# A change to a kernel

A Trainium2 kernel in raw Bass. Each change is traced through the code before it is run; then its result is given, and at the end why.

## The inputs

The reference program's inputs, by name, type and shape:

~~~text
r_x_dense: float32 [512, 13]
r_x_sparse: int32 [512, 26]
L0_rec_emb_tables: float32 [26, 12500, 32]
L0_rec_lin_tables: float32 [26, 12500]
L0_rec_W0: float32 [845, 1024]
L0_rec_b0: float32 [1024]
L0_rec_W1: float32 [1024, 512]
L0_rec_b1: float32 [512]
L0_rec_W2: float32 [512, 256]
L0_rec_b2: float32 [256]
L0_rec_Wout: float32 [256, 1]
L0_rec_bout: float32 [1]
~~~

## The kernel

This version passes the check below.

~~~python
from contextlib import ExitStack
import concourse.bass as bass
from concourse import mybir
ALU = mybir.AluOpType
ACT = mybir.ActivationFunctionType
AX = mybir.AxisListType
F32 = mybir.dt.float32
I32 = mybir.dt.int32
U8 = mybir.dt.uint8
P = 128
BLOCK = 32
BANK = 512
QUADS = 6
SLICES = QUADS + 1
TAIL_SLICE = QUADS
ORDER = [TAIL_SLICE] + list(range(QUADS))
BLOCKS = 16
RING = 4
QUARTERS = P // BLOCK
BY_ROW = ((4, 7), (4, 11), (4, 15))
LOADED = 8
BATCHES = len(BY_ROW) * P // LOADED
ACT_WEIGHTS = range(16, 18)
ACT_SINGLE = [range(18 + n, 19 + n) for n in range(10)]
SP_BATCHES = (range(0, 16), range(28, 48))
def gather_order():
    order = [(TAIL_SLICE, 0)]
    for b in range(BLOCKS):
        if b % 2 == 1 and b != BLOCKS - 1:
            order.append((TAIL_SLICE, b // 2 + 1))
        order += [(q, b) for q in range(QUADS) if (q, b) not in BY_ROW]
    return order
def deepfm(nc, table, slots, single_slots, w0, w1, w2, dense_t, columns, bias, out_weights, out):
    rows, ROW = table.shape
    D = ROW - 1
    BATCH = out.shape[0]
    EXTRA = dense_t.shape[0]
    IN, H1 = w0.shape
    H2, H3 = w2.shape
    PAIR = P // 2
    TAIL = PAIR + EXTRA
    FEATURES = (IN - EXTRA) // D
    VOCAB = rows // FEATURES
    PAIRS = BLOCKS // 2
    GATHERS = slots.shape[2]
    ROW_BYTES = 4 * ROW
    FIRST = 2 * QUADS + 2
    M1, M2, M3 = H1 // P, H2 // P, H3 // P
    assert BATCH == BLOCKS * BLOCK and D == BLOCK and QUADS * P + TAIL == IN and H3 == 2 * P
    BOUT, SEL = 0, 1
    COLUMNS = columns.shape[1]
    with ExitStack() as ctx:
        def sb(name, shape, dt=F32):
            return ctx.enter_context(nc.sbuf_tensor(name, shape, dt))
        def ps(name, shape):
            return ctx.enter_context(nc.psum_tensor(name, shape, F32))
        def sem(name):
            return ctx.enter_context(nc.semaphore(name))
        slot = sb("slot", [P, 2, GATHERS], I32)
        wrap = sb("wrap", [P, GATHERS])
        wrapped = sb("wrapped", [P, GATHERS])
        low = sb("low", [P, GATHERS])
        row_id = sb("row_id", [P, GATHERS], I32)
        single_slot = sb("single_slot", [BATCHES, 3, LOADED], I32)
        single_wrap = sb("single_wrap", [BATCHES, LOADED])
        single_wrapped = sb("single_wrapped", [BATCHES, LOADED])
        single_low = sb("single_low", [BATCHES, LOADED])
        first_byte = sb("first_byte", [BATCHES, LOADED], I32)
        quad_rows = sb("quad_rows", [P, QUADS, BLOCKS, ROW])
        pair_rows = sb("pair_rows", [P, PAIRS, ROW])
        x_t = sb("x_t", [P, SLICES, BATCH])
        w0_sb = sb("w0_sb", [P, SLICES, H1])
        w1_sb = sb("w1_sb", [P, M1, H2])
        w2_sb = sb("w2_sb", [P, M2, H3])
        col = sb("col", [P, COLUMNS])
        weight = sb("weight", [P, 1])
        warm = sb("warm", [1, 1])
        quad_squares = sb("quad_squares", [P, BLOCKS, QUADS, D])
        pair_squares = sb("pair_squares", [P, PAIRS, D])
        quad_sq = sb("quad_sq", [P, BLOCKS])
        pair_sq = sb("pair_sq", [P, PAIRS])
        quad_lin = sb("quad_lin", [P, BLOCKS])
        part = sb("part", [P, BLOCKS])
        pair_part = sb("pair_part", [P, PAIRS])
        emb_sum = sb("emb_sum", [P, BATCH])
        bias_row = sb("bias_row", [1, H2 + H3])
        one_row = sb("one_row", [1, BLOCK])
        out_weight = sb("out_weight", [P, H3 // QUARTERS])
        r1 = sb("r1", [P, BLOCKS, H1 // QUARTERS])
        r2 = sb("r2", [P, BLOCKS, H2 // QUARTERS])
        h1_t = sb("h1_t", [P, BLOCKS, M1, BLOCK])
        h2_t = sb("h2_t", [P, BLOCKS, M2, BLOCK])
        r3 = sb("r3", [P, BLOCKS, H3 // QUARTERS])
        dnn = sb("dnn", [P, BLOCKS])
        s_sq = sb("s_sq", [P, BATCH])
        probs = sb("probs", [1, BATCH])
        ps1 = ps("ps1", [P, M1 // 2, 2, BANK // 2])
        ps2 = ps("ps2", [P, M2 // 2, 2, BANK // 2])
        ps3 = ps("ps3", [P, M3, BANK // 2])
        ps_row = ps("ps_row", [P, BANK])
        slot_loaded = [sem(f"slot_loaded{n}") for n in range(2)]
        single_slot_loaded = sem("single_slot_loaded")
        single_step = sem("single_step")
        first_bytes_ready = sem("first_bytes_ready")
        row_landed = [sem(f"row_landed{n}") for n in range(len(BY_ROW))]
        col_loaded = sem("col_loaded")
        dense_loaded = sem("dense_loaded")
        w0_loaded = [sem(f"w0_loaded{k}") for k in range(SLICES)]
        w1_loaded = [sem(f"w1_loaded{k}") for k in range(2)]
        w2_loaded = sem("w2_loaded")
        warm_set = sem("warm_set")
        id_step = sem("id_step")
        ids_ready = sem("ids_ready")
        stored = sem("stored")
        weight_set = sem("weight_set")
        zeroed = sem("zeroed")
        one_set = sem("one_set")
        bias_loaded = sem("bias_loaded")
        out_weight_loaded = sem("out_weight_loaded")
        pair_gathered = [sem(f"pair_gathered{n}") for n in range(BLOCKS // 2)]
        gathered = [[sem(f"gathered{b}_{q}") for q in range(QUADS)] for b in range(RING)]
        x_ready = [sem(f"x_ready{b}") for b in range(BLOCKS)]
        l0_done = sem("l0_done")
        r1_ready = sem("r1_ready")
        h1_t_ready = sem("h1_t_ready")
        l1_done = sem("l1_done")
        r2_ready = sem("r2_ready")
        h2_t_ready = sem("h2_t_ready")
        l2_done = sem("l2_done")
        dnn_ready = sem("dnn_ready")
        emb_step = sem("emb_step")
        emb_ready = sem("emb_ready")
        squares_ready = sem("squares_ready")
        lin_ready = sem("lin_ready")
        pair_part_ready = sem("pair_part_ready")
        part_ready = sem("part_ready")
        part_full = sem("part_full")
        s_done = sem("s_done")
        s_sq_ready = sem("s_sq_ready")
        logit_done = sem("logit_done")
        probs_ready = sem("probs_ready")
        l0_out = [[ps1[:, 2 * n + half, 0, 0:P] for half in range(2)] for n in range(2)]
        l1_out = ps2[:, 0, 0, 0:H2 // QUARTERS]
        l2_out = ps2[:, 1, 0, 0:H3 // QUARTERS]
        s_out = ps3[0:BLOCK, 0, 0:D]
        row_out = ps_row[0:1, 0:BLOCK]
        cols = [slice(b * BLOCK, (b + 1) * BLOCK) for b in range(BLOCKS)]
        block = ctx.enter_context(nc.Block())
        table_bytes = table.rearrange("a b -> (a b)").bitcast(U8)
        def fetch_rows(queue, engine, batches):
            queue.wait_ge(first_bytes_ready, 1)
            for batch in batches:
                _, at = nc.values_load_multi_w_load_instructions(
                    first_byte[batch:batch + 1, :], engines=[engine], min_val=0, max_val=(rows - 1) * ROW_BYTES,
                    skip_runtime_bounds_check_because="VectorE has clamped these rows into the table")
                for single, byte in enumerate(at, batch * LOADED):
                    unit, p = divmod(single, P)
                    q, b = BY_ROW[unit]
                    queue.dma_start(quad_rows[p:p + 1, q, b, :].bitcast(U8),
                                    table_bytes[bass.ds(byte, ROW_BYTES)].rearrange("(a b) -> a b", a=1)
                                    ).then_inc(row_landed[unit], 16)
        @block.sync
        def _(sp):
            sp.dma_start(slot[:, :, 0:FIRST], slots[:, :, 0:FIRST]).then_inc(slot_loaded[0], 16)
            sp.dma_start(single_slot[:], single_slots).then_inc(single_slot_loaded, 16)
            sp.dma_start(slot[:, :, FIRST:GATHERS], slots[:, :, FIRST:GATHERS]).then_inc(slot_loaded[1], 16)
            for batches in SP_BATCHES:
                fetch_rows(sp, mybir.EngineType.SP, batches)
            whole = out.rearrange("(a b) -> a b", a=1)
            last = (BLOCKS - 1) * BLOCK
            sp.wait_ge(probs_ready, BLOCKS - 1)
            sp.dma_start(whole[:, 0:last], probs[:, 0:last]).then_inc(stored, 16)
            sp.wait_ge(probs_ready, BLOCKS)
            sp.dma_start(whole[:, last:], probs[:, last:]).then_inc(stored, 16)
            sp.wait_ge(stored, 32)
        @block.gpsimd
        def _(pool):
            def gather(done, dst, at):
                pool.indirect_dma_start(
                    out=dst, out_offset=None, in_=table,
                    in_offset=bass.IndirectOffsetOnAxis(ap=row_id[:, at:at + 1], axis=0),
                ).then_inc(done, 16)
            pool.wait_ge(ids_ready, 1)
            for at, (k, b) in enumerate(gather_order()):
                if at == FIRST:
                    pool.wait_ge(ids_ready, 2)
                if k == TAIL_SLICE:
                    gather(pair_gathered[b], pair_rows[:, b, :], at)
                else:
                    if k == 0 and b >= RING:
                        pool.wait_ge(x_ready[b - RING], SLICES)
                    gather(gathered[b % RING][k], quad_rows[:, k, b, :], at)
        @block.vector
        def _(dve):
            nc.vector.memset(warm[:], 0.0).then_inc(warm_set, 1)
            nc.vector.memset(weight[:], 0.5).then_inc(weight_set, 1)
            def row_ids(piece, some):
                raw, row0 = slot[:, 0, some], slot[:, 1, some]
                dve.wait_ge(slot_loaded[piece], 16)
                nc.vector.tensor_scalar(wrap[:, some], raw, 0.0, float(VOCAB), ALU.is_lt, ALU.mult
                                        ).then_inc(id_step, 1)
                nc.vector.scalar_tensor_tensor(low[:, some], raw, float(VOCAB - 1), row0, ALU.min, ALU.add
                                               ).then_inc(id_step, 1)
                dve.wait_ge(id_step, 3 * piece + 2)
                nc.vector.tensor_tensor(wrapped[:, some], wrap[:, some], low[:, some], ALU.add
                                        ).then_inc(id_step, 1)
                dve.wait_ge(id_step, 3 * piece + 3)
                nc.vector.tensor_tensor(row_id[:, some], wrapped[:, some], row0, ALU.max).then_inc(ids_ready, 1)
            row_ids(0, slice(0, FIRST))
            raw, row0, byte0 = (single_slot[:, n, :] for n in range(3))
            dve.wait_ge(single_slot_loaded, 16)
            nc.vector.tensor_scalar(single_wrap[:], raw, 0.0, float(VOCAB), ALU.is_lt, ALU.mult).then_inc(single_step, 1)
            nc.vector.scalar_tensor_tensor(single_low[:], raw, float(VOCAB - 1), row0, ALU.min, ALU.add
                                           ).then_inc(single_step, 1)
            dve.wait_ge(single_step, 2)
            nc.vector.tensor_tensor(single_wrapped[:], single_wrap[:], single_low[:], ALU.add).then_inc(single_step, 1)
            dve.wait_ge(single_step, 3)
            nc.vector.scalar_tensor_tensor(first_byte[:], single_wrapped[:], float(ROW_BYTES), byte0, ALU.mult, ALU.max
                                           ).then_inc(first_bytes_ready, 1)
            row_ids(1, slice(FIRST, GATHERS))
            nc.vector.memset(s_sq[:], 0.0).then_inc(zeroed, 1)
            nc.vector.memset(one_row[:], 1.0).then_inc(one_set, 1)
            def turn_quads(n, quads):
                for q in quads:
                    if (q, n) in BY_ROW:
                        dve.wait_ge(row_landed[BY_ROW.index((q, n))], P * 16)
                    else:
                        before = sum((q, b) not in BY_ROW for b in range(n % RING, n, RING))
                        dve.wait_ge(gathered[n % RING][q], before * 16 + 16)
                    nc.vector.transpose(x_t[:, q, cols[n]], quad_rows[:, q, n, 0:D]
                                        ).then_inc(x_ready[n], 1)
            def sum_block(n):
                half, pair = n % 2, n // 2
                rows_ = slice(half * PAIR, (half + 1) * PAIR)
                dve.wait_ge(x_ready[n], SLICES)
                nc.vector.tensor_reduce(emb_sum[:, cols[n]],
                                        x_t[:, 0:QUADS, cols[n]].rearrange("p q b -> p b q"),
                                        AX.X, ALU.add).then_inc(emb_step, 1)
                nc.vector.tensor_reduce(quad_lin[:, n:n + 1], quad_rows[:, :, n:n + 1, D].rearrange("p q n -> p n q"),
                                        AX.X, ALU.add).then_inc(lin_ready, 1)
                dve.wait_ge(emb_step, n + 1)
                nc.vector.tensor_tensor(emb_sum[0:PAIR, cols[n]], emb_sum[0:PAIR, cols[n]],
                                        x_t[0:PAIR, TAIL_SLICE, cols[n]], ALU.add).then_inc(emb_ready, 1)
                dve.wait_ge(lin_ready, n + 1)
                dve.wait_ge(squares_ready, n + 1)
                nc.vector.scalar_tensor_tensor(part[:, n:n + 1], quad_sq[:, n:n + 1], -0.5, quad_lin[:, n:n + 1],
                                               ALU.mult, ALU.add).then_inc(part_ready, 1)
                if half == 0:
                    nc.vector.scalar_tensor_tensor(pair_part[:, pair:pair + 1], pair_sq[:, pair:pair + 1], -0.5,
                                                   pair_rows[:, pair, D:D + 1], ALU.mult, ALU.add
                                                   ).then_inc(pair_part_ready, 1)
                dve.wait_ge(part_ready, n + 1)
                dve.wait_ge(pair_part_ready, n // 2 + 1)
                nc.vector.tensor_tensor(part[rows_, n:n + 1], part[rows_, n:n + 1], pair_part[rows_, pair:pair + 1],
                                        ALU.add).then_inc(part_full, 1)
            def turn_pair(n):
                dve.wait_ge(pair_gathered[n // 2], 16)
                for h in range(2):
                    nc.vector.transpose(x_t[0:PAIR, TAIL_SLICE, cols[n + h]],
                                        pair_rows[h * PAIR:(h + 1) * PAIR, n // 2, 0:D]
                                        ).then_inc(x_ready[n + h], 1)
            turn_pair(0)
            turn_quads(0, range(QUADS))
            dve.wait_ge(out_weight_loaded, 16)
            for n in range(BLOCKS):
                more = n + 1 < BLOCKS
                for part_ in range(2):
                    dve.wait_ge(l0_done, 2 * n + part_ + 1)
                    nc.vector.tensor_scalar(r1[:, n, part_ * P:(part_ + 1) * P], l0_out[n % 2][part_], 0.0, None,
                                            ALU.max).then_inc(r1_ready, 1)
                    dve.wait_ge(r1_ready, 2 * n + part_ + 1)
                    nc.vector.transpose(h1_t[:, n, part_ * M1 // 2:(part_ + 1) * M1 // 2, :],
                                        r1[:, n, part_ * P:(part_ + 1) * P].rearrange("p (c i) -> p c i", i=BLOCK)
                                        ).then_inc(h1_t_ready, 1)
                if more:
                    if n % 2 == 0 and n + 2 < BLOCKS:
                        turn_pair(n + 2)
                    turn_quads(n + 1, [0])
                sum_block(n)
                if more:
                    turn_quads(n + 1, [1])
                dve.wait_ge(l1_done, n + 1)
                nc.vector.tensor_scalar(r2[:, n, :], l1_out, 0.0, None, ALU.max).then_inc(r2_ready, 1)
                dve.wait_ge(r2_ready, n + 1)
                nc.vector.transpose(h2_t[:, n], r2[:, n, :].rearrange("p (c i) -> p c i", i=BLOCK)
                                    ).then_inc(h2_t_ready, 1)
                if more:
                    turn_quads(n + 1, [2])
                dve.wait_ge(l2_done, n + 1)
                nc.vector.scalar_tensor_tensor(r3[:, n, :], l2_out, 0.0, out_weight[:], ALU.max, ALU.mult,
                                               accum_out=dnn[:, n:n + 1]).then_inc(dnn_ready, 1)
                if more:
                    turn_quads(n + 1, [3, 4, 5])
        @block.tensor
        def _(pe):
            def quarter(weights, j):
                return weights.rearrange("p (c j i) -> p j c i", j=QUARTERS, i=BLOCK)[:, j]
            def in_quarter(ps_, j):
                return ps_[j * BLOCK:(j + 1) * BLOCK, :].rearrange("p (c i) -> p c i", i=BLOCK)
            def l0_slices(n, places):
                for i in places:
                    k = ORDER[i]
                    rows_ = TAIL if k == TAIL_SLICE else P
                    if n == 0:
                        pe.wait_ge(w0_loaded[k], 16)
                    pe.wait_ge(x_ready[n], i + 1)
                    for half in range(2):
                        some = slice(half * M1 // 2, (half + 1) * M1 // 2)
                        for j in range(QUARTERS):
                            mm = nc.tensor.matmul(in_quarter(l0_out[n % 2][half], j), x_t[0:rows_, k, cols[n]],
                                                  quarter(w0_sb[0:rows_, k, :], j)[:, some],
                                                  start=(i == 0), stop=(i == SLICES - 1), skip_group_check=True)
                        if i == SLICES - 1:
                            mm.then_inc(l0_done, 1)
            def l1_bias(n):
                for j in range(QUARTERS):
                    nc.tensor.matmul(in_quarter(l1_out, j), one_row[:], quarter(bias_row[:, 0:H2], j),
                                     start=True, stop=False, skip_group_check=True)
            def l1_all(n):
                for c in range(M1):
                    if c % (M1 // 2) == 0:
                        if n == 0:
                            pe.wait_ge(w1_loaded[c // (M1 // 2)], 16)
                        pe.wait_ge(h1_t_ready, 2 * n + c // (M1 // 2) + 1)
                    for j in range(QUARTERS):
                        mm = nc.tensor.matmul(in_quarter(l1_out, j), h1_t[:, n, c, :],
                                              quarter(w1_sb[:, c, :], j), start=False, stop=(c == M1 - 1),
                                              skip_group_check=True)
                mm.then_inc(l1_done, 1)
            def l2_all(n):
                for j in range(QUARTERS):
                    nc.tensor.matmul(in_quarter(l2_out, j), one_row[:], quarter(bias_row[:, H2:], j),
                                     start=True, stop=False, skip_group_check=True)
                if n == 0:
                    pe.wait_ge(w2_loaded, 16)
                pe.wait_ge(h2_t_ready, n + 1)
                for c in range(M2):
                    for j in range(QUARTERS):
                        mm = nc.tensor.matmul(in_quarter(l2_out, j), h2_t[:, n, c, :],
                                              quarter(w2_sb[:, c, :], j), start=False, stop=(c == M2 - 1),
                                              skip_group_check=True)
                mm.then_inc(l2_done, 1)
            def sum_features(n):
                pe.wait_ge(emb_ready, n + 1)
                nc.tensor.matmul(s_out, col[:, SEL:SEL + BLOCK], emb_sum[:, cols[n]], start=True, stop=True
                                 ).then_inc(s_done, 1)
            def logits(n):
                if n > 0:
                    pe.wait_ge(probs_ready, n)
                pe.wait_ge(part_full, n + 1)
                nc.tensor.matmul(row_out, part[:, n:n + 1], col[:, SEL:SEL + BLOCK],
                                 start=True, stop=False, skip_group_check=True)
                pe.wait_ge(s_sq_ready, n + 1)
                nc.tensor.matmul(row_out, weight[:], s_sq[:, cols[n]], start=False, stop=False,
                                 skip_group_check=True)
                pe.wait_ge(dnn_ready, n + 1)
                nc.tensor.matmul(row_out, dnn[:, n:n + 1], col[:, SEL:SEL + BLOCK],
                                 start=False, stop=True, skip_group_check=True).then_inc(logit_done, 1)
            pe.wait_ge(dense_loaded, 16)
            pe.wait_ge(col_loaded, 16)
            pe.wait_ge(weight_set, 1)
            pe.wait_ge(one_set, 1)
            pe.wait_ge(bias_loaded, 16)
            l0_slices(0, range(SLICES))
            for n in range(BLOCKS):
                more = n + 1 < BLOCKS
                l1_bias(n)
                if more:
                    l0_slices(n + 1, [0])
                l1_all(n)
                if more:
                    l0_slices(n + 1, [1, 2])
                sum_features(n)
                l2_all(n)
                if more:
                    l0_slices(n + 1, [3])
                logits(n)
                if more:
                    l0_slices(n + 1, [4, 5, 6])
        @block.scalar
        def _(act):
            act.wait_ge(slot_loaded[0], 16)
            act.dma_start(x_t[PAIR:TAIL, TAIL_SLICE, :], dense_t).then_inc(dense_loaded, 16)
            act.dma_start(w0_sb[0:TAIL, TAIL_SLICE, :], w0[QUADS * P:IN, :]).then_inc(w0_loaded[TAIL_SLICE], 16)
            act.dma_start(col[:], columns).then_inc(col_loaded, 16)
            for k in range(QUADS):
                act.dma_start(w0_sb[:, k, :], w0[k * P:k * P + P, :]).then_inc(w0_loaded[k], 16)
            act.dma_start(bias_row[:], bias).then_inc(bias_loaded, 16)
            act.dma_start(out_weight[:], out_weights).then_inc(out_weight_loaded, 16)
            fetch_rows(act, mybir.EngineType.Activation, ACT_WEIGHTS)
            w1_rows = w1.rearrange("(m p) n -> p m n", p=P)
            half = M1 // 2
            for n in range(2):
                act.dma_start(w1_sb[:, n * half:(n + 1) * half, :], w1_rows[:, n * half:(n + 1) * half, :]
                              ).then_inc(w1_loaded[n], 16)
            act.dma_start(w2_sb[:], w2.rearrange("(m p) n -> p m n", p=P)).then_inc(w2_loaded, 16)
            act.wait_ge(warm_set, 1)
            nc.scalar.activation(warm[:], warm[:], ACT.Sigmoid)
            act.wait_ge(col_loaded, 16)
            for n in range(BLOCKS):
                act.wait_ge(x_ready[n], SLICES)
                if n % 2 == 0:
                    nc.scalar.activation(pair_squares[:, n // 2, :], pair_rows[:, n // 2, 0:D], ACT.Square,
                                         accum_out=pair_sq[:, n // 2:n // 2 + 1])
                nc.scalar.activation(quad_squares[:, n], quad_rows[:, :, n, 0:D], ACT.Square,
                                     accum_out=quad_sq[:, n:n + 1]).then_inc(squares_ready, 1)
                if n < len(ACT_SINGLE):
                    fetch_rows(act, mybir.EngineType.Activation, ACT_SINGLE[n])
                act.wait_ge(zeroed, 1)
                act.wait_ge(s_done, n + 1)
                nc.scalar.activation(s_sq[0:BLOCK, cols[n]], s_out, ACT.Square).then_inc(s_sq_ready, 1)
                act.wait_ge(logit_done, n + 1)
                nc.scalar.activation(probs[:, cols[n]], row_out, ACT.Sigmoid,
                                     bias=col[0:1, BOUT:BOUT + 1]).then_inc(probs_ready, 1)
def kernel(r_x_dense, r_x_sparse, L0_rec_emb_tables, L0_rec_lin_tables, L0_rec_W0, L0_rec_b0,
           L0_rec_W1, L0_rec_b1, L0_rec_W2, L0_rec_b2, L0_rec_Wout, L0_rec_bout):
    import numpy as np
    import concourse.bacc as bacc
    from concourse.bass_utils import run_bass_kernel_spmd
    emb, lin = np.asarray(L0_rec_emb_tables), np.asarray(L0_rec_lin_tables)
    features, vocab, d = emb.shape
    batch = r_x_sparse.shape[0]
    per_quad = P // BLOCK
    blocks = batch // BLOCK
    table = np.concatenate([emb, lin[:, :, None]], axis=2).reshape(features * vocab, d + 1)
    def by_gather(x):
        x = x.reshape(blocks, BLOCK, features).transpose(0, 2, 1)
        columns = []
        for k, b in gather_order():
            if k == TAIL_SLICE:
                columns.append(x[2 * b:2 * b + 2, QUADS * per_quad:, :].reshape(P))
            else:
                columns.append(x[b, k * per_quad:(k + 1) * per_quad, :].reshape(P))
        return np.stack(columns, axis=1)
    first_row = np.broadcast_to(np.arange(0, features * vocab, vocab, dtype=np.int32), (batch, features))
    slots = np.stack([by_gather(np.asarray(r_x_sparse)), by_gather(first_row)], axis=1)
    def by_row(x):
        x = x.reshape(blocks, BLOCK, features).transpose(0, 2, 1)
        return np.concatenate([x[b, q * per_quad:(q + 1) * per_quad, :].reshape(P) for q, b in BY_ROW])
    row_bytes = 4 * (d + 1)
    single_slots = np.stack([by_row(np.asarray(r_x_sparse)).reshape(BATCHES, LOADED),
                             by_row(first_row).reshape(BATCHES, LOADED),
                             by_row(first_row * np.int32(row_bytes)).reshape(BATCHES, LOADED)], axis=1)
    bout = np.broadcast_to(np.asarray(L0_rec_bout).reshape(1, 1), (P, 1))
    sel = np.tile(np.eye(BLOCK, dtype=np.float32), (per_quad, per_quad))
    columns = np.concatenate([bout, sel], axis=1)
    dense = np.asarray(r_x_dense)
    arrays = {
        "table": table, "slots": slots, "single_slots": single_slots,
        "w0": np.concatenate([np.asarray(L0_rec_W0), np.asarray(L0_rec_b0)[None, :]], axis=0),
        "w1": np.asarray(L0_rec_W1), "w2": np.asarray(L0_rec_W2),
        "dense_t": np.concatenate([dense.T, np.ones((1, batch), dense.dtype)], axis=0), "columns": columns,
        "bias": np.concatenate([np.asarray(L0_rec_b1), np.asarray(L0_rec_b2)])[None, :],
        "out_weights": np.repeat(np.asarray(L0_rec_Wout).reshape(-1, per_quad, BLOCK).transpose(1, 0, 2).reshape(per_quad, -1),
                              BLOCK, axis=0),
    }
    arrays = {k: np.ascontiguousarray(a) for k, a in arrays.items()}
    nc = bacc.Bacc("TRN2", target_bir_lowering=False, num_devices=1)
    args = [nc.dram_tensor(k, a.shape, mybir.dt.from_np(a.dtype), kind="ExternalInput").ap()
            for k, a in arrays.items()]
    out = nc.dram_tensor("out", (batch,), F32, kind="ExternalOutput").ap()
    deepfm(nc, *args, out)
    r = run_bass_kernel_spmd(nc, [arrays], core_ids=[0])
    return r.results[0]["out"]
~~~

## The check

Each version is built for the chip and then run in the instruction-level simulator with its race detector on. The run must end, and the outputs must be finite and agree with the reference within bounds. A version can fail by a data race, a semaphore race, a deadlock, NaN or inf, wrong values, a read of memory that it has not written, or a refusal by the build. The simulator fills memory that was never written with NaN and refuses most reads of bytes that still belong to an earlier tile. The race detector takes semaphore waits and drains, with what follows from them, as order. Queue order serves between TensorE's matmuls and transposes, except in the row-tile case below; on another engine it does not order a compute instruction's write after an earlier compute instruction's read, whatever the distance. It also counts as data races, when nothing orders them, two engines on one PSUM bank and 32-partition quadrant, reads included; two matmuls from different row tiles of one tiling mode into one bank and quadrant; and two Pool instructions in which different Q7 cores both read or both write the same 16 partitions, the cores being counted from each operand's start partition. A wait on an engine's compute instruction covers its earlier compute instructions. Most reads of SBUF or PSUM bytes last written under another tensor's name are refused, padding included.

## Change 1, to the kernel above

~~~diff
--- before.py
+++ after.py
@@ -17,12 +17,11 @@
 BLOCKS = 16
 RING = 4
 QUARTERS = P // BLOCK
-BY_ROW = ((4, 7), (4, 11), (4, 15))
-LOADED = 8
+BY_ROW = ((4, 6), (4, 10), (4, 15))
+LOADED = 32
 BATCHES = len(BY_ROW) * P // LOADED
-ACT_WEIGHTS = range(16, 18)
-ACT_SINGLE = [range(18 + n, 19 + n) for n in range(10)]
-SP_BATCHES = (range(0, 16), range(28, 48))
+SP_ROWS = [(unit * P + a, n) for unit in range(3) for a, n in ((0, 32), (32, 32), (64, 32), (96, 16))]
+ACT_ROWS = {2: (112, 16), 6: (P + 112, 16), 10: (2 * P + 112, 16)}
 def gather_order():
     order = [(TAIL_SLICE, 0)]
     for b in range(BLOCKS):
@@ -30,7 +29,7 @@
             order.append((TAIL_SLICE, b // 2 + 1))
         order += [(q, b) for q in range(QUADS) if (q, b) not in BY_ROW]
     return order
-def deepfm(nc, table, slots, single_slots, w0, w1, w2, dense_t, columns, bias, out_weights, out):
+def deepfm(nc, table, slots, single_slots, w0, w1, w2, dense_t, columns, spreads, out):
     rows, ROW = table.shape
     D = ROW - 1
     BATCH = out.shape[0]
@@ -83,9 +82,8 @@
         part = sb("part", [P, BLOCKS])
         pair_part = sb("pair_part", [P, PAIRS])
         emb_sum = sb("emb_sum", [P, BATCH])
-        bias_row = sb("bias_row", [1, H2 + H3])
-        one_row = sb("one_row", [1, BLOCK])
-        out_weight = sb("out_weight", [P, H3 // QUARTERS])
+        spread = sb("spread", [P, (H3 + H2 + H3) // QUARTERS])
+        zero_row = sb("zero_row", [1, P])
         r1 = sb("r1", [P, BLOCKS, H1 // QUARTERS])
         r2 = sb("r2", [P, BLOCKS, H2 // QUARTERS])
         h1_t = sb("h1_t", [P, BLOCKS, M1, BLOCK])
@@ -114,9 +112,11 @@
         stored = sem("stored")
         weight_set = sem("weight_set")
         zeroed = sem("zeroed")
-        one_set = sem("one_set")
-        bias_loaded = sem("bias_loaded")
-        out_weight_loaded = sem("out_weight_loaded")
+        zero_row_set = sem("zero_row_set")
+        spread_loaded = sem("spread_loaded")
+        opened = sem("opened")
+        l1_biased = sem("l1_biased")
+        l2_biased = sem("l2_biased")
         pair_gathered = [sem(f"pair_gathered{n}") for n in range(BLOCKS // 2)]
         gathered = [[sem(f"gathered{b}_{q}") for q in range(QUADS)] for b in range(RING)]
         x_ready = [sem(f"x_ready{b}") for b in range(BLOCKS)]
@@ -142,30 +142,34 @@
         l0_out = [[ps1[:, 2 * n + half, 0, 0:P] for half in range(2)] for n in range(2)]
         l1_out = ps2[:, 0, 0, 0:H2 // QUARTERS]
         l2_out = ps2[:, 1, 0, 0:H3 // QUARTERS]
+        out_weight = spread[:, 0:H3 // QUARTERS]
+        l1_bias = spread[:, H3 // QUARTERS:(H3 + H2) // QUARTERS]
+        l2_bias = spread[:, (H3 + H2) // QUARTERS:]
         s_out = ps3[0:BLOCK, 0, 0:D]
         row_out = ps_row[0:1, 0:BLOCK]
         cols = [slice(b * BLOCK, (b + 1) * BLOCK) for b in range(BLOCKS)]
         block = ctx.enter_context(nc.Block())
         table_bytes = table.rearrange("a b -> (a b)").bitcast(U8)
-        def fetch_rows(queue, engine, batches):
+        def fetch_rows(queue, engine, first, count):
+            batch, at = divmod(first, LOADED)
             queue.wait_ge(first_bytes_ready, 1)
-            for batch in batches:
-                _, at = nc.values_load_multi_w_load_instructions(
-                    first_byte[batch:batch + 1, :], engines=[engine], min_val=0, max_val=(rows - 1) * ROW_BYTES,
-                    skip_runtime_bounds_check_because="VectorE has clamped these rows into the table")
-                for single, byte in enumerate(at, batch * LOADED):
-                    unit, p = divmod(single, P)
-                    q, b = BY_ROW[unit]
-                    queue.dma_start(quad_rows[p:p + 1, q, b, :].bitcast(U8),
-                                    table_bytes[bass.ds(byte, ROW_BYTES)].rearrange("(a b) -> a b", a=1)
-                                    ).then_inc(row_landed[unit], 16)
+            _, bytes_ = nc.values_load_multi_w_load_instructions(
+                first_byte[batch:batch + 1, at:at + count], engines=[engine], min_val=0,
+                max_val=(rows - 1) * ROW_BYTES,
+                skip_runtime_bounds_check_because="VectorE has clamped these rows into the table")
+            for single, byte in enumerate(bytes_, first):
+                unit, p = divmod(single, P)
+                q, b = BY_ROW[unit]
+                queue.dma_start(quad_rows[p:p + 1, q, b, :].bitcast(U8),
+                                table_bytes[bass.ds(byte, ROW_BYTES)].rearrange("(a b) -> a b", a=1)
+                                ).then_inc(row_landed[unit], 16)
         @block.sync
         def _(sp):
             sp.dma_start(slot[:, :, 0:FIRST], slots[:, :, 0:FIRST]).then_inc(slot_loaded[0], 16)
             sp.dma_start(single_slot[:], single_slots).then_inc(single_slot_loaded, 16)
             sp.dma_start(slot[:, :, FIRST:GATHERS], slots[:, :, FIRST:GATHERS]).then_inc(slot_loaded[1], 16)
-            for batches in SP_BATCHES:
-                fetch_rows(sp, mybir.EngineType.SP, batches)
+            for first, count in SP_ROWS:
+                fetch_rows(sp, mybir.EngineType.SP, first, count)
             whole = out.rearrange("(a b) -> a b", a=1)
             last = (BLOCKS - 1) * BLOCK
             sp.wait_ge(probs_ready, BLOCKS - 1)
@@ -194,6 +198,7 @@
         def _(dve):
             nc.vector.memset(warm[:], 0.0).then_inc(warm_set, 1)
             nc.vector.memset(weight[:], 0.5).then_inc(weight_set, 1)
+            nc.vector.memset(zero_row[:], 0.0).then_inc(zero_row_set, 1)
             def row_ids(piece, some):
                 raw, row0 = slot[:, 0, some], slot[:, 1, some]
                 dve.wait_ge(slot_loaded[piece], 16)
@@ -219,7 +224,6 @@
                                            ).then_inc(first_bytes_ready, 1)
             row_ids(1, slice(FIRST, GATHERS))
             nc.vector.memset(s_sq[:], 0.0).then_inc(zeroed, 1)
-            nc.vector.memset(one_row[:], 1.0).then_inc(one_set, 1)
             def turn_quads(n, quads):
                 for q in quads:
                     if (q, n) in BY_ROW:
@@ -261,7 +265,10 @@
                                         ).then_inc(x_ready[n + h], 1)
             turn_pair(0)
             turn_quads(0, range(QUADS))
-            dve.wait_ge(out_weight_loaded, 16)
+            dve.wait_ge(spread_loaded, 16)
+            dve.wait_ge(opened, 2)
+            nc.vector.tensor_copy(l1_out, l1_bias).then_inc(l1_biased, 1)
+            nc.vector.tensor_copy(l2_out, l2_bias).then_inc(l2_biased, 1)
             for n in range(BLOCKS):
                 more = n + 1 < BLOCKS
                 for part_ in range(2):
@@ -285,11 +292,14 @@
                 nc.vector.transpose(h2_t[:, n], r2[:, n, :].rearrange("p (c i) -> p c i", i=BLOCK)
                                     ).then_inc(h2_t_ready, 1)
                 if more:
+                    nc.vector.tensor_copy(l1_out, l1_bias).then_inc(l1_biased, 1)
                     turn_quads(n + 1, [2])
                 dve.wait_ge(l2_done, n + 1)
-                nc.vector.scalar_tensor_tensor(r3[:, n, :], l2_out, 0.0, out_weight[:], ALU.max, ALU.mult,
+                nc.vector.scalar_tensor_tensor(r3[:, n, :], l2_out, 0.0, out_weight, ALU.max, ALU.mult,
                                                accum_out=dnn[:, n:n + 1]).then_inc(dnn_ready, 1)
                 if more:
+                    dve.wait_ge(dnn_ready, n + 1)
+                    nc.vector.tensor_copy(l2_out, l2_bias).then_inc(l2_biased, 1)
                     turn_quads(n + 1, [3, 4, 5])
         @block.tensor
         def _(pe):
@@ -312,11 +322,16 @@
                                                   start=(i == 0), stop=(i == SLICES - 1), skip_group_check=True)
                         if i == SLICES - 1:
                             mm.then_inc(l0_done, 1)
-            def l1_bias(n):
-                for j in range(QUARTERS):
-                    nc.tensor.matmul(in_quarter(l1_out, j), one_row[:], quarter(bias_row[:, 0:H2], j),
-                                     start=True, stop=False, skip_group_check=True)
+            def open_sums():
+                pe.wait_ge(zero_row_set, 1)
+                for out_ in (l1_out, l2_out):
+                    width = out_.shape[1]
+                    for j in range(QUARTERS):
+                        mm = nc.tensor.matmul(out_[j * BLOCK:(j + 1) * BLOCK, :], zero_row[:, 0:BLOCK],
+                                              zero_row[:, 0:width], start=True, stop=False, skip_group_check=True)
+                    mm.then_inc(opened, 1)
             def l1_all(n):
+                pe.wait_ge(l1_biased, n + 1)
                 for c in range(M1):
                     if c % (M1 // 2) == 0:
                         if n == 0:
@@ -328,9 +343,7 @@
                                               skip_group_check=True)
                 mm.then_inc(l1_done, 1)
             def l2_all(n):
-                for j in range(QUARTERS):
-                    nc.tensor.matmul(in_quarter(l2_out, j), one_row[:], quarter(bias_row[:, H2:], j),
-                                     start=True, stop=False, skip_group_check=True)
+                pe.wait_ge(l2_biased, n + 1)
                 if n == 0:
                     pe.wait_ge(w2_loaded, 16)
                 pe.wait_ge(h2_t_ready, n + 1)
@@ -356,27 +369,25 @@
                 pe.wait_ge(dnn_ready, n + 1)
                 nc.tensor.matmul(row_out, dnn[:, n:n + 1], col[:, SEL:SEL + BLOCK],
                                  start=False, stop=True, skip_group_check=True).then_inc(logit_done, 1)
+            open_sums()
             pe.wait_ge(dense_loaded, 16)
             pe.wait_ge(col_loaded, 16)
             pe.wait_ge(weight_set, 1)
-            pe.wait_ge(one_set, 1)
-            pe.wait_ge(bias_loaded, 16)
             l0_slices(0, range(SLICES))
             for n in range(BLOCKS):
                 more = n + 1 < BLOCKS
-                l1_bias(n)
                 if more:
                     l0_slices(n + 1, [0])
                 l1_all(n)
                 if more:
                     l0_slices(n + 1, [1, 2])
+                if n > 0:
+                    logits(n - 1)
                 sum_features(n)
                 l2_all(n)
                 if more:
-                    l0_slices(n + 1, [3])
-                logits(n)
-                if more:
-                    l0_slices(n + 1, [4, 5, 6])
+                    l0_slices(n + 1, [3, 4, 5, 6])
+            logits(BLOCKS - 1)
         @block.scalar
         def _(act):
             act.wait_ge(slot_loaded[0], 16)
@@ -385,9 +396,7 @@
             act.dma_start(col[:], columns).then_inc(col_loaded, 16)
             for k in range(QUADS):
                 act.dma_start(w0_sb[:, k, :], w0[k * P:k * P + P, :]).then_inc(w0_loaded[k], 16)
-            act.dma_start(bias_row[:], bias).then_inc(bias_loaded, 16)
-            act.dma_start(out_weight[:], out_weights).then_inc(out_weight_loaded, 16)
-            fetch_rows(act, mybir.EngineType.Activation, ACT_WEIGHTS)
+            act.dma_start(spread[:], spreads).then_inc(spread_loaded, 16)
             w1_rows = w1.rearrange("(m p) n -> p m n", p=P)
             half = M1 // 2
             for n in range(2):
@@ -404,9 +413,10 @@
                                          accum_out=pair_sq[:, n // 2:n // 2 + 1])
                 nc.scalar.activation(quad_squares[:, n], quad_rows[:, :, n, 0:D], ACT.Square,
                                      accum_out=quad_sq[:, n:n + 1]).then_inc(squares_ready, 1)
-                if n < len(ACT_SINGLE):
-                    fetch_rows(act, mybir.EngineType.Activation, ACT_SINGLE[n])
-                act.wait_ge(zeroed, 1)
+                if n in ACT_ROWS:
+                    fetch_rows(act, mybir.EngineType.Activation, *ACT_ROWS[n])
+                if n == 0:
+                    act.wait_ge(zeroed, 1)
                 act.wait_ge(s_done, n + 1)
                 nc.scalar.activation(s_sq[0:BLOCK, cols[n]], s_out, ACT.Square).then_inc(s_sq_ready, 1)
                 act.wait_ge(logit_done, n + 1)
@@ -441,6 +451,8 @@
     single_slots = np.stack([by_row(np.asarray(r_x_sparse)).reshape(BATCHES, LOADED),
                              by_row(first_row).reshape(BATCHES, LOADED),
                              by_row(first_row * np.int32(row_bytes)).reshape(BATCHES, LOADED)], axis=1)
+    def spread(x):
+        return np.repeat(np.asarray(x).reshape(-1, per_quad, BLOCK).transpose(1, 0, 2).reshape(per_quad, -1), BLOCK, axis=0)
     bout = np.broadcast_to(np.asarray(L0_rec_bout).reshape(1, 1), (P, 1))
     sel = np.tile(np.eye(BLOCK, dtype=np.float32), (per_quad, per_quad))
     columns = np.concatenate([bout, sel], axis=1)
@@ -450,9 +462,7 @@
         "w0": np.concatenate([np.asarray(L0_rec_W0), np.asarray(L0_rec_b0)[None, :]], axis=0),
         "w1": np.asarray(L0_rec_W1), "w2": np.asarray(L0_rec_W2),
         "dense_t": np.concatenate([dense.T, np.ones((1, batch), dense.dtype)], axis=0), "columns": columns,
-        "bias": np.concatenate([np.asarray(L0_rec_b1), np.asarray(L0_rec_b2)])[None, :],
-        "out_weights": np.repeat(np.asarray(L0_rec_Wout).reshape(-1, per_quad, BLOCK).transpose(1, 0, 2).reshape(per_quad, -1),
-                              BLOCK, axis=0),
+        "spreads": np.concatenate([spread(L0_rec_Wout), spread(L0_rec_b1), spread(L0_rec_b2)], axis=1),
     }
     arrays = {k: np.ascontiguousarray(a) for k, a in arrays.items()}
     nc = bacc.Bacc("TRN2", target_bir_lowering=False, num_devices=1)
~~~

### Trace

1. The diff in order.
- Constants: `BY_ROW` becomes (4,6), (4,10), (4,15); `LOADED` 8 to 32; `SP_ROWS` and `ACT_ROWS` replace the batch ranges.
- Signature and inputs: `bias` and `out_weights` give way to `spreads`.
- SBUF: `bias_row`, `one_row` and `out_weight` go; `spread` and `zero_row` come.
- Semaphores: `one_set`, `bias_loaded`, `out_weight_loaded` go; `zero_row_set`, `spread_loaded`, `opened`, `l1_biased`, `l2_biased` come.
- `fetch_rows` loads one slice of up to 32 values.
- VectorE: memset of `zero_row`; copies of `l1_bias` and `l2_bias` into PSUM.
- TensorE: `open_sums`; `l1_bias(n)` is gone; `l1_all` and `l2_all` wait for the seeds; `logits(n - 1)` moves into trip n; places 3 to 6 are merged; `logits(BLOCKS - 1)` comes last.
- ScalarE: one `spread` load; fetches at n = 2, 6, 10; `zeroed` waited only at n = 0.
- Host: `spread(x)` builds the three parts.

2. Fetch ranges. BATCHES = 3*128/32 = 12. SP takes 32+32+32+16 = 112 rows of each unit, ScalarE takes the other 16 at 112, 240 and 368. `divmod(112, 32)` = (3, 16), so `first_byte[3:4, 16:32]`; `divmod(96, 32)` = (3, 0), count 16. Each unit gets 128 DMAs, matching the wait `P * 16`. The slices stay in [12, 32]. Whether 32 live registers on an engine fit is not shown by any line here; no verdict rests on it.

3. Ring counts with the new `BY_ROW`. For q = 4, residue 2: blocks 2 and 14 are gathered. At n = 14, `before` counts blocks 2, 6, 10 outside `BY_ROW`: 1, so the wait is 32, the second gather's value. Residue 3: blocks 3, 7, 11 are gathered, waits 16, 32, 48. Consistent.

4. PSUM sizes. `l0_out` indexes `ps1` up to 3, one 2 KiB bank each. `l1_out` is `ps2[:, 0]` and `l2_out` is `ps2[:, 1]`, separate banks. Does anything clear their bits after `open_sums`? The only `start=True` there is now in `open_sums`, one per quadrant j and bank. The Trainium skill's PSUM page says VectorE writes neither set nor clear the bits, and a matmul without the first flag adds where the bit is set. The seeds are therefore added to, in every block.

5. Are the seed copies ordered? First: `dve.wait_ge(opened, 2)` covers both banks' opening matmuls. `l1_all(0)` waits `l1_biased` 1, `l2_all(0)` waits `l2_biased` 1. Later for L1: the read into `r2` increments `r2_ready`, and `dve.wait_ge(r2_ready, n + 1)` stands before the transpose and the copy. For L2: `dve.wait_ge(dnn_ready, n + 1)` stands directly before the copy. TensorE's previous writes are covered by `l1_done` and `l2_done`. Both banks are handed over by semaphores. The writes are fp32 into PSUM, which VectorE may do.

6. New names. `zero_row` is memset under `zero_row_set` and awaited in `open_sums`. `spread` is loaded whole and VectorE waits `spread_loaded` before its first seed and before `out_weight` is used. Width: (256 + H2 + 256)/4 columns, split at H3/4 and (H3+H2)/4; the host order Wout, b1, b2 agrees. `zeroed` at n = 0 alone covers the later writes of `s_sq`, since the memset is finished by then.

7. Moved `logits`. Who waits for it? ScalarE's trip n is unchanged: squares of n, then `act.wait_ge(s_done, n + 1)`, then `act.wait_ge(logit_done, n + 1)`, then probs. So the squares of block n+1 come only after `logits(n)` is complete. Can TensorE always reach `logits(n)` without those squares?

8. Trip 0. TensorE: `l0_slices(1, [0])`, `l1_all(0)`, `l0_slices(1, [1, 2])`, no logits, `sum_features(0)`, `l2_all(0)`, `l0_slices(1, [3, 4, 5, 6])`. VectorE: both h1 parts, `turn_pair(2)` giving `x_ready[2]` = 1, `turn_quads(1, [0])`, `sum_block(0)`. The latter waits `squares_ready` 1, which ScalarE gives at its n = 0 without logits. `turn_quads(1, [1])` follows, then the rest; `x_ready[1]` reaches 7. ScalarE does `s_sq` of 0 after `s_done` 1, then stands at `logit_done >= 1`. `squares_ready` = 1.

9. Trip 1. TensorE: `l0_slices(2, [0])` needs `x_ready[2] >= 1`, met. `l1_all(1)` needs `l1_biased` 2 and `h1_t_ready` 4, both reached. `l0_slices(2, [1, 2])`: place 1 needs 2, place 2 needs `x_ready[2] >= 3`. VectorE's trip 1: n is odd, so no `turn_pair`; `turn_quads(2, [0])` makes `x_ready[2]` = 2. Then `sum_block(1)` comes to `dve.wait_ge(squares_ready, n + 1)`, that is 2. The third increment of `x_ready[2]` is in `turn_quads(2, [1])`, which stands after `sum_block(1)` on the same in-order queue.

10. Is the cycle closed? TensorE at `x_ready[2] >= 3` waits for VectorE. VectorE at `squares_ready >= 2` waits for ScalarE's squares of block 1. ScalarE at `logit_done >= 1` waits for `logits(0)`. That now follows `l0_slices(2, [1, 2])` on TensorE. No other line increments these three semaphores. In the version before, `logits(0)` stood in trip 0, needing only block 0's `part_full`, `s_sq_ready` and `dnn_ready`, so the cycle did not exist. The loop is independent of timing.

11. Does anything fail earlier? Up to this point the accesses include those of steps 5, 6, 8 and 9. The ps_row bank is not yet used. SP's fetches write only (4,6), (4,10), (4,15), which nobody reads yet. No race is found before the stop.

12. Forecast: the three-engine cycle at n = 1 is certain on every schedule and comes before any later risk. The register count for 32 loaded values remains a lesser chance of a build refusal. The kernel is expected to hang.

Verdict before the run: it deadlocks (chance of passing: 3 in 100).

### Result

The version deadlocked.

~~~text
DeadlockException: Deadlock detected!
simulate(): machine quiescent with 50 timeline(s) still parked — deadlock:
  core 0 I-1088: parked on SemWait { wait: SyncWait { sync_type: semaphore, id: 197, ant_name: Some("probs_ready"), wait_mode: sem_ge_imm, wait_value: Some(15), wait_reg: None }, receive_overhead_ns: 0 }
  core 0 I-1220: parked on SemWait { wait: SyncWait { sync_type: semaphore, id: 165, ant_name: Some("x_ready2"), wait_mode: sem_ge_imm, wait_value: Some(7), wait_reg: None }, receive_overhead_ns: 8 }
  core 0 I-1518: parked on SemWait { wait: SyncWait { sync_type: semaphore, id: 189, ant_name: Some("squares_ready"), wait_mode: sem_ge_imm, wait_value: Some(2), wait_reg: None }, receive_overhead_ns: 7 }
  core 0 I-2370: parked on SemWait { wait: SyncWait { sync_type: semaphore, id: 165, ant_name: Some("x_ready2"), wait_mode: sem_ge_imm, wait_value: Some(3), wait_reg: None }, receive_overhead_ns: 29 }
[cut]
~~~

## Trying a fix

Step 10 found this cycle. I-2370 is TensorE's `x_ready2` wait for 3, I-1518 is VectorE's `squares_ready` wait for 2; ScalarE's `logit_done` wait is likely in the cut part. `logits(n - 1)` must precede place 2; before `[1, 2]` suffices.

~~~diff
--- before.py
+++ after.py
@@ -380,8 +380,8 @@
                     l0_slices(n + 1, [0])
                 l1_all(n)
-                if more:
-                    l0_slices(n + 1, [1, 2])
                 if n > 0:
                     logits(n - 1)
+                if more:
+                    l0_slices(n + 1, [1, 2])
                 sum_features(n)
                 l2_all(n)
~~~

`logits(n - 1)` needs only block n-1's sums, squares and `dnn`, all reachable without `x_ready[n + 1] >= 3`. ScalarE can then square block n, `sum_block(n)` ends and quad 1 is turned. `s_out` and `row_out` keep their handovers, since `logits(n - 1)` still precedes `sum_features(n)`. The remaining risk is what the stop hid: accumulation onto VectorE's PSUM seeds and the later row fetches. The counts and order recounted for both hold, so a pass is likely. Chance of passing: 86 in 100.

The patched version passed the check.

The run confirms that the three-engine cycle is gone and that seeding and row fetches pass; the patched version was not run on a chip. The patch cures the fault, keeping `logits` a trip late; place 1 also loses its lead over it. "Must precede" holds only for this ScalarE and VectorE order: ScalarE could square block n before its `logit_done` wait. "Needs only" omits `pe.wait_ge(probs_ready, n)`, which in the call `logits(n - 1)` asks for n - 1. That wait hands over `row_out`; the place before `sum_features(n)` accounts for `s_out` alone. ScalarE's wait is not in the printed lines and follows from the code alone.

## Why change 1 failed

The deciding rule comes from the code: each of the three waits is met only by an increment behind another of them. Before the change, `logits(n)` stood in trip n, ahead of place 2 of block n + 2 in trip n + 1, and that order protected these lines. A chip would hang too, since the Trainium skill's page on debugging hangs lists unsatisfiable semaphore waits as a cause.

The trace in hindsight. The forecast was right. Steps 9 and 10 decided it, and they hold: two of the three waits are in the message with the values traced, and the third follows from the code. The recount of step 3 agrees: `before` is 1 at n = 14, giving a wait of 32. The register doubt of step 2, which rested on no printed line, is settled: the kernel was built and simulated. The seeding of steps 4 and 5 is also in the patched version, which keeps `open_sums` and both copies and passed.

To carry over. When a change moves a stage later in one engine's queue, list what that engine must now wait for before it. Then check whether the engines that supply those waits need that stage's result first, directly or through another engine.
